# A change to a kernel

A Trainium2 kernel in Tile for eight cores. Each change is traced through the code before it is run; then its result is given, and at the end why.

## The inputs

From the reference program:

~~~python
kernel_name = 'mk_macaron_d1_jaxref_r8_64c3c9'
_drawn_inputs = setup_float32
def setup_float32(seed: int=0):
    np.random.seed(seed)
    _w = jnp.asarray
    def _L0_attn_setup():
        import jax, jax.numpy as jnp
        import numpy as np
        import math
        DIM = 128
        HEADS = 16
        DIM_K = DIM // HEADS
        SEQ = 256
        def _rope_tables(seq_len, dim):
            pos = jnp.arange(seq_len, dtype=jnp.float32)[:, None]
            freqs = jnp.exp(jnp.arange(0, dim, 2, dtype=jnp.float32) * (-math.log(10000.0) / dim))
            ang = pos * freqs
            return (jnp.cos(ang), jnp.sin(ang))
        def _apply_rope(x, cos, sin):
            even = x[..., ::2]
            odd = x[..., 1::2]
            return jnp.concatenate([even * cos - odd * sin, even * sin + odd * cos], axis=-1)
        key = jax.random.key(0)
        ks = jax.random.split(key, 6)
        B, S, D = (2, SEQ, DIM)
        scale = 1.0 / math.sqrt(D)
        return {'x': jax.random.normal(ks[0], (B, S, D), dtype=jnp.float32), 'wq': jax.random.normal(ks[1], (D, D), dtype=jnp.float32) * scale, 'wk': jax.random.normal(ks[2], (D, D), dtype=jnp.float32) * scale, 'wv': jax.random.normal(ks[3], (D, D), dtype=jnp.float32) * scale, 'wo_w': jax.random.normal(ks[4], (D, D), dtype=jnp.float32) * scale, 'wo_b': jax.random.normal(ks[5], (D,), dtype=jnp.float32) * 0.01}
    _L0_attn_in = _L0_attn_setup()
    def _L0_ffn_setup():
        import jax, jax.numpy as jnp
        import numpy as np
        E = 16
        K = 4
        B, S, H, I = (4, 128, 128, 256)
        key = jax.random.key(0)
        k0, k1, k2, k3 = jax.random.split(key, 4)
        scale = 0.02
        return {'hidden_states': jax.random.normal(k0, (B, S, H), jnp.float32), 'router_w': jax.random.normal(k1, (H, E), jnp.float32) * scale, 'router_b': jnp.zeros((E,), jnp.float32), 'w1': jax.random.normal(k2, (E, H, I), jnp.float32) * scale, 'b1': jnp.zeros((E, I), jnp.float32), 'w2': jax.random.normal(k3, (E, I, H), jnp.float32) * scale, 'b2': jnp.zeros((E, H), jnp.float32)}
    _L0_ffn_in = _L0_ffn_setup()
    _d = {'L0_attn_x': _L0_attn_in['x'], 'L0_attn_wq': _L0_attn_in['wq'], 'L0_attn_wk': _L0_attn_in['wk'], 'L0_attn_wv': _L0_attn_in['wv'], 'L0_attn_wo_w': _L0_attn_in['wo_w'], 'L0_attn_wo_b': _L0_attn_in['wo_b'], 'L0_ffn_router_w': _L0_ffn_in['router_w'], 'L0_ffn_router_b': _L0_ffn_in['router_b'], 'L0_ffn_w1': _L0_ffn_in['w1'], 'L0_ffn_b1': _L0_ffn_in['b1'], 'L0_ffn_w2': _L0_ffn_in['w2'], 'L0_ffn_b2': _L0_ffn_in['b2']}
    _x0 = _d['L0_attn_x']
    _d['L0_attn_x'] = jax.random.normal(jax.random.fold_in(jax.random.key(0), 1), (1, 2048, 128), dtype=_x0.dtype)
    del _x0
    return _d
def setup_float32(seed=0):
    import zlib
    import numpy as np
    out = dict(_drawn_inputs(seed))
    spreads = {'L0_ffn_router_b': (0.0, 0.1), 'L0_ffn_b1': (0.0, 0.8), 'L0_ffn_b2': (0.0, 0.1)}
    factors = {'L0_attn_wo_b': 4.698, 'L0_ffn_w1': 2.998, 'L0_ffn_w2': 2.694}
    for name, (base, spread) in spreads.items():
        noise = np.random.default_rng([zlib.crc32(name.encode()), seed]).standard_normal(out[name].shape)
        drawn = base * np.exp(spread * noise) if base else spread * noise
        out[name] = jnp.asarray(drawn.astype(out[name].dtype))
    for name, factor in factors.items():
        out[name] = (out[name] * factor).astype(out[name].dtype)
    return out
def setup_inputs():
    return {k: jnp.asarray(v).astype(jnp.bfloat16) for k, v in setup_float32(0).items()}
~~~

## The kernel

This version passes the check below.

~~~python
import math
import ml_dtypes
import numpy as np
import concourse.bass as bass
from concourse import mybir
BF = mybir.dt.bfloat16
F32 = mybir.dt.float32
U32 = mybir.dt.uint32
ALU = mybir.AluOpType
ACTF = mybir.ActivationFunctionType
AX = mybir.AxisListType
E, I, H = 16, 256, 128
NH, DK = 16, 8
KC = 128 + NH * 9
GROUPS = [list(range(8))]
NP_BF = ml_dtypes.bfloat16
def input_shard_spec():
    return {"L0_attn_x": (None, ("core_a", "core_b", "hbm"), None)}
def _rope_table():
    pos = np.arange(2048, dtype=np.float32)[:, None]
    freqs = np.exp(np.arange(0, 128, 2, dtype=np.float32) * (-math.log(10000.0) / 128)).astype(np.float32)
    ang = (pos * freqs).astype(np.float32)
    cos, sin = np.cos(ang), np.sin(ang)
    out = np.zeros((8, 128, 2, 256), np.float32)
    for r in range(8):
        for t in range(2):
            rows = r * 256 + 2 * np.arange(128) + t
            for half in range(2):
                out[r, half * 64:(half + 1) * 64, 0, t * 128:(t + 1) * 128] = cos[rows].T
                out[r, half * 64:(half + 1) * 64, 1, t * 128:(t + 1) * 128] = sin[rows].T
    return out.reshape(8, 128, 512)
def _consts():
    ident = np.eye(128, dtype=np.float32)
    mask = np.zeros((128, 4), np.float32)
    mask[np.arange(128), (np.arange(128) // 8) % 4] = 1.0
    iota = np.tile(np.arange(16, dtype=np.uint32), (128, 4)).view(np.float32)
    return np.concatenate([ident, mask, iota], axis=1)
def kernel(tc, ins, outs):
    nc = tc.nc
    x_in = ins["L0_attn_x"]
    rope_dram = nc.inline_tensor(_rope_table(), name="rope_tab")
    const_dram = nc.inline_tensor(_consts(), name="const_tab")
    ind_dram = nc.inline_tensor(np.repeat(np.eye(16), 128, axis=1).astype(NP_BF), name="ind_tab")
    from contextlib import ExitStack
    with ExitStack() as ctx:
        P = ctx.enter_context(tc.sbuf_pool(name="persist", bufs=1))
        W = ctx.enter_context(tc.sbuf_pool(name="work", bufs=2))
        HB = ctx.enter_context(tc.sbuf_pool(name="hid", bufs=6))
        SM = ctx.enter_context(tc.sbuf_pool(name="small", bufs=4))
        PB = ctx.enter_context(tc.sbuf_pool(name="probs", bufs=4))
        PS = ctx.enter_context(tc.psum_pool(name="ps", bufs=3))
        PA = ctx.enter_context(tc.psum_pool(name="pa", bufs=1))
        x_bf = P.tile([128, 2, H], BF, name="x_bf")
        cst = P.tile([128, 196], F32, name="cst")
        ident = cst[:, 0:128]
        maskj = cst[:, 128:132]
        iota4 = cst[:, 132:196].bitcast(U32).rearrange("p (j e) -> p j e", j=4)
        b1p = P.tile([128, I], BF, name="b1p")
        ind = P.tile([128, 16 * 128], BF, name="ind")
        warm = P.tile([128, 512], BF, name="warm")
        econ = P.tile([128, 3], F32, name="econ")
        nhalf = P.tile([128, 1], F32, name="nhalf")
        w1 = [P.tile([128, 4, I], BF, name=f"w1_{j}") for j in range(4)]
        w2 = [P.tile([128, 4, I], BF, name=f"w2_{j}") for j in range(4)]
        rw = P.tile([128, E], BF, name="rw")
        rb = P.tile([128, E], BF, name="rb")
        b2r = P.tile([16, H], BF, name="b2r")
        wraw = P.tile([128, 4, 128], BF, name="wraw")
        wob = P.tile([128, H], BF, name="wob")
        rope = P.tile([128, 2, 256], F32, name="rope")
        nc.vector.memset(warm[:], 0.0)
        nc.vector.memset(b1p[:], 0.0)
        nc.vector.memset(ind[:], 0.0)
        nc.gpsimd.memset(nhalf[:], -0.5)
        nc.gpsimd.memset(econ[:], math.e)
        def load_w1(j, eng):
            eng.dma_start(out=w1[j][:], in_=ins["L0_ffn_w1"][4 * j:4 * j + 4, :, :].rearrange("e h i -> h e i"))
        def load_w2(j, eng):
            eng.dma_start(out=w2[j][:], in_=ins["L0_ffn_w2"][4 * j:4 * j + 4, :, :].rearrange("e (p c) h -> p e (c h)", c=2))
        def row(ap, n):
            return ap.rearrange("(o e) -> o e", o=1).broadcast_to([128, n])
        pid = nc.partition_id()
        nc.sync.dma_start(out=x_bf[:], in_=x_in[0, :, :].rearrange("(p t) h -> p t h", t=2))
        nc.scalar.dma_start(out=cst[:], in_=const_dram[:, :])
        load_w1(0, nc.sync)
        nc.scalar.dma_start(out=b1p[0:16, :], in_=ins["L0_ffn_b1"][:, :])
        nc.sync.dma_start(out=rw[:], in_=ins["L0_ffn_router_w"][:, :])
        nc.scalar.dma_start(out=ind[0:16, :], in_=ind_dram[:, :])
        nc.sync.dma_start(out=rb[:], in_=row(ins["L0_ffn_router_b"][:], E))
        nc.scalar.preload_act_table(ACTF.Gelu)
        load_w1(1, nc.sync)
        load_w2(0, nc.sync)
        nc.sync.dma_start(out=b2r[:], in_=ins["L0_ffn_b2"][:, :])
        load_w1(2, nc.sync)
        load_w2(1, nc.sync)
        load_w1(3, nc.sync)
        load_w2(2, nc.sync)
        load_w2(3, nc.sync)
        nc.scalar.dma_start(out=wraw[:, 0, :], in_=ins["L0_attn_wq"][:, :])
        nc.scalar.dma_start(out=wraw[:, 1, :], in_=ins["L0_attn_wk"][:, :])
        nc.sync.dma_start(out=wraw[:, 2, :], in_=ins["L0_attn_wv"][:, :])
        nc.sync.dma_start(out=wraw[:, 3, :], in_=ins["L0_attn_wo_w"][:, :])
        nc.sync.dma_start(out=rope[:].rearrange("p a b -> p (a b)"), in_=rope_dram[bass.ds(pid, 1), :, :].rearrange("o p f -> (o p) f"))
        nc.sync.dma_start(out=wob[:], in_=row(ins["L0_attn_wo_b"][:], H))
        pool_slot = [nc.gpsimd.compute_val((nc.gpsimd.partition_id() + (i + 1)) % 8) if False else (nc.gpsimd.partition_id() + (i + 1)) % 8 for i in range(7)]
        wps = PS.tile([128, 512], F32, tag="sc", name="wps")
        for _ in range(7):
            nc.tensor.matmul(wps[:], lhsT=warm[:, 0:128], rhs=warm[:], start=True, stop=True)
        identb = P.tile([128, 128], BF, name="identb")
        def ln_stats(src):
            st = SM.tile([128, 6], F32, tag="st", name="st")
            nc.vector.bn_stats(out=st[:], in_=src)
            mv = SM.tile([128, 2], F32, tag="mv", name="mv")
            nc.vector.bn_aggr(out=mv[:], in_=st[:])
            rs = SM.tile([128, 1], F32, tag="rs", name="rs")
            ve = SM.tile([128, 1], F32, tag="ve", name="ve")
            nc.vector.tensor_scalar_add(ve[:], mv[:, 1:2], 1e-5)
            nc.gpsimd.tensor_tensor(out=rs[:], in0=ve[:], in1=nhalf[:], op=ALU.pow)
            return mv, rs
        def ln_apply(src, dst, mv, rs):
            nc.vector.tensor_scalar(out=dst, in0=src, scalar1=mv[:, 0:1], scalar2=rs[:], op0=ALU.subtract, op1=ALU.mult)
        rwf = P.tile([128, E], F32, name="rwf")
        class Moe:
            def __init__(self, t, xs, nm):
                self.t, self.xs, self.nm = t, xs, f"{nm}{t}"
                self.early = nm == "a"
                self.hT = {}
                self.hp = {}
                self.xT = P.tile([128, H], BF, name=f"xT{self.nm}")
            def pre(self):
                mv, rs = ln_stats(self.xs)
                yield
                xn = W.tile([128, H], F32, tag="xn", name="xn")
                ln_apply(self.xs, xn[:], mv, rs)
                ch = PA.tile([128, 512], F32, tag=f"pa{self.t}", name="ch")
                pt, pl, pc, pb = ch[:, 0:128], ch[:, 128:144], ch[0:16, 144:272], ch[:, 272:400]
                nc.tensor.transpose(out=pt, in_=xn[:], identity=ident)
                nc.vector.tensor_copy(out=self.xT[:], in_=pt)
                xTf = W.tile([128, H], F32, tag="xTf", name="xTf")
                if self.early:
                    nc.scalar.copy(out=xTf[:], in_=pt)
                else:
                    nc.vector.tensor_copy(out=xTf[:], in_=pt)
                yield
                nc.tensor.matmul(pl, lhsT=xTf[:], rhs=rwf[:], start=True, stop=True)
                lg = SM.tile([128, E], F32, tag="lg", name="lg")
                nc.vector.tensor_tensor(out=lg[:], in0=pl, in1=rb[:], op=ALU.add)
                v8 = SM.tile([128, 8], F32, tag="v8", name="v8")
                nc.vector.max(out=v8[:], in_=lg[:])
                z = SM.tile([128, 3], F32, tag="z", name="z")
                nc.vector.tensor_tensor(out=z[:], in0=v8[:, 1:4], in1=v8[:, 0:1].broadcast_to([128, 3]), op=ALU.subtract)
                ez = P.tile([128, 4], F32, name=f"ez{self.nm}")
                nc.gpsimd.memset(ez[:, 0:1], 1.0)
                nc.gpsimd.tensor_tensor(out=ez[:, 1:4], in0=econ[:], in1=z[:], op=ALU.pow)
                i8 = SM.tile([128, 8], U32, tag="i8", name="i8")
                nc.vector.max_index(out=i8[:], in_max=v8[:], in_values=lg[:])
                eq = SM.tile([128, 4, E], F32, tag="eq", name="eq")
                nc.vector.tensor_tensor(out=eq[:], in0=iota4, in1=i8[:, 0:4].unsqueeze(2).broadcast_to([128, 4, E]), op=ALU.is_equal)
                ssum = SM.tile([128, 1], F32, tag="ssum", name="ssum")
                nc.vector.tensor_reduce(out=ssum[:], in_=ez[:], axis=AX.X, op=ALU.add)
                eqw = SM.tile([128, 4, E], F32, tag="eqw", name="eqw")
                nc.vector.tensor_tensor(out=eqw[:], in0=eq[:], in1=ez[:].unsqueeze(2).broadcast_to([128, 4, E]), op=ALU.mult)
                ri = SM.tile([128, 1], F32, tag="ri", name="ri")
                nc.vector.reciprocal(out=ri[:], in_=ssum[:])
                em = SM.tile([128, E], F32, tag="em", name="em")
                nc.vector.tensor_reduce(out=em[:], in_=eqw[:].rearrange("p j e -> p e j"), axis=AX.X, op=ALU.add)
                self.cw = P.tile([128, E], F32, name=f"cw{self.nm}")
                nc.vector.tensor_scalar(out=self.cw[:], in0=em[:], scalar1=ri[:], scalar2=0.5, op0=ALU.mult, op1=ALU.mult)
                yield
                nc.tensor.transpose(out=pc, in_=self.cw[:], identity=ident)
                cT = SM.tile([16, 128], BF, tag="cT", name="cT")
                nc.vector.tensor_copy(out=cT[:], in_=pc)
                yield
                nc.tensor.matmul(pb, lhsT=cT[:], rhs=b2r[:], start=True, stop=True)
                self.acc = [P.tile([128, H], F32, name=f"acc{self.nm}_{k}") for k in range(2)]
                nc.vector.tensor_tensor(out=self.acc[0][:], in0=pb, in1=self.xs, op=ALU.add)
                self.po = PA.tile([128, 2, 2, H], F32, tag=f"pa{self.t}", name="po")
                yield
            def bias(self, u):
                hp = PS.tile([128, 2, 4, 128], F32, tag="sc", name="hp")
                for c in range(2):
                    nc.tensor.matmul(hp[:, c, :, :], lhsT=b1p[:].rearrange("e (p c) -> e c p", c=2)[:, c, :],
                                     rhs=ind[:, u * 512:(u + 1) * 512], start=True, stop=True, skip_group_check=True)
                self.hp[u] = hp
            def l1(self, u):
                if u not in self.hp:
                    self.bias(u)
                hp = self.hp.pop(u)
                for c in range(2):
                    for ee in range(4):
                        wt = w1[u][:, ee, :].rearrange("h (p c) -> h c p", c=2)
                        nc.tensor.matmul(hp[:, c, ee, :], lhsT=wt[:, c, :], rhs=self.xT[:], start=False, stop=True,
                                         skip_group_check=True)
                hT = HB.tile([128, 2, 4, 128], BF, tag="hT", name="hT")
                nc.scalar.activation(out=hT[:].rearrange("p c e n -> p (c e n)"), in_=hp[:].rearrange("p c e n -> p (c e n)"), func=ACTF.Gelu)
                self.hT[u] = hT
            def l2(self, u):
                hT = self.hT.pop(u)
                for k in range(2):
                    po = self.po[:, k, :, :]
                    for e2 in range(2):
                        ee = 2 * k + e2
                        for c in range(2):
                            nc.tensor.matmul(po[:, e2, :], lhsT=hT[:, c, ee, :], rhs=w2[u][:, ee, c * 128:(c + 1) * 128],
                                             start=(c == 0), stop=(c == 1))
                    for e2 in range(2):
                        e = 4 * u + 2 * k + e2
                        if e == 1:
                            nc.vector.tensor_scalar(out=self.acc[1][:], in0=po[:, e2, :], scalar1=self.cw[:, e:e + 1], scalar2=None, op0=ALU.mult)
                        else:
                            nc.vector.scalar_tensor_tensor(out=self.acc[e2][:], in0=po[:, e2, :], scalar=self.cw[:, e:e + 1], in1=self.acc[e2][:],
                                                           op0=ALU.mult, op1=ALU.add)
            def final(self, dst):
                nc.vector.tensor_tensor(out=dst, in0=self.acc[0][:], in1=self.acc[1][:], op=ALU.add)
        def step(g, n=1):
            for _ in range(n):
                next(g, None)
        wT = P.tile([128, 6, 128], BF, name="wT")
        def prep_weights():
            pw = PS.tile([128, 4, 128], BF, tag="sc", name="pw")
            for i in range(4):
                nc.tensor.transpose(out=pw[:, i, :], in_=wraw[:, i, :], identity=identb[:])
            yield
            for i in range(2):
                pt = pw[:, i, :].rearrange("p (e two) -> p two e", two=2)
                for half in range(2):
                    nc.scalar.copy(out=wT[:, 2 * i, 64 * half:64 * half + 64], in_=pt[:, half, :])
                nc.scalar.mul(wT[:, 2 * i + 1, 0:64], pt[:, 1, :], -1.0)
                nc.scalar.copy(out=wT[:, 2 * i + 1, 64:128], in_=pt[:, 0, :])
            nc.scalar.copy(out=wT[:, 4:6, :], in_=pw[:, 2:4, :])
        x1 = [P.tile([128, H], F32, name=f"x1_{t}") for t in range(2)]
        kv_own = [P.tile([128, KC], BF, name=f"kv_own{t}") for t in range(2)]
        kv_rem = [P.tile([128, 8, KC], BF, name=f"kv_rem{t}") for t in range(2)]
        kv_ord = [P.tile([128, 7, KC], BF, name=f"kv_ord{t}") for t in range(2)]
        qm = P.tile([128, 2, 4, 128], BF, name="qm")
        for t in range(2):
            nc.gpsimd.memset(kv_own[t][:, 128:KC], 1.0)
        def heads(ap, d):
            return ap.rearrange("p (h d) -> p h d", h=NH)
        def qkv(t, cc):
            mv, rs = ln_stats(x1[t][:])
            xn = W.tile([128, H], BF, tag="xnb", name="xnb")
            ln_apply(x1[t][:], xn[:], mv, rs)
            ps = PS.tile([128, 2, 512], F32, tag="sc", name="qkvps")
            pt = ps[:, 0, 0:64].bitcast(BF)
            pk = ps[:, 0, 128:384].rearrange("p (a n) -> p a n", a=2)
            pv_ = ps[:, 0, 384:512]
            pq = ps[:, 1, 0:256].rearrange("p (a n) -> p a n", a=2)
            nc.tensor.transpose(out=pt, in_=xn[:], identity=identb[:])
            xT2 = W.tile([128, H], BF, tag="xT2", name="xT2")
            nc.vector.tensor_copy(out=xT2[:], in_=pt)
            yield
            for ab in range(2):
                nc.tensor.matmul(pk[:, ab, :], lhsT=wT[:, 2 + ab, :], rhs=xT2[:], start=True, stop=True)
            nc.tensor.matmul(pv_, lhsT=xT2[:], rhs=wT[:, 4, :], start=True, stop=True)
            for ab in range(2):
                nc.tensor.matmul(pq[:, ab, :], lhsT=wT[:, ab, :], rhs=xT2[:], start=True, stop=True)
            nc.scalar.copy(out=heads(kv_own[t][:, 128:KC], 9)[:, :, 0:8], in_=heads(pv_, 8))
            t1 = W.tile([128, 2, 128], F32, tag="t1", name="t1")
            nc.vector.tensor_tensor(out=t1[:], in0=pk, in1=rope[:, :, t * 128:(t + 1) * 128], op=ALU.mult)
            nc.vector.tensor_tensor(out=kv_own[t][:, 0:128], in0=t1[:, 0, :], in1=t1[:, 1, :], op=ALU.add)
            recv = cc.sems[t]
            inc = cc.remote_dma_broadcast_einops(kv_rem[t][:], kv_own[t][:], remote_sem=recv, repeat="R p f -> S p R f")
            cc.wait_inc(recv, inc, acquire=[kv_rem[t][:]])
            t2 = W.tile([128, 2, 128], F32, tag="t2", name="t2")
            nc.vector.tensor_tensor(out=t2[:], in0=pq, in1=rope[:, :, t * 128:(t + 1) * 128], op=ALU.mult)
            qT = W.tile([128, 128], BF, tag="qT", name="qT")
            nc.vector.tensor_tensor(out=qT[:], in0=t2[:, 0, :], in1=t2[:, 1, :], op=ALU.add)
            for j in range(4):
                nc.vector.tensor_scalar(out=qm[:, t, j, :], in0=qT[:], scalar1=maskj[:, j:j + 1], scalar2=None, op0=ALU.mult)
            yield
        def reorder(t):
            for i in range(7):
                nc.gpsimd.tensor_copy(out=kv_ord[t][:, i, :], in_=kv_rem[t][:, bass.ds(pool_slot[i], 1), :].rearrange("p o f -> p (o f)"))
        scale = 1.0 / math.sqrt(DK)
        att = [P.tile([128, H], BF, name=f"att{t}") for t in range(2)]
        x2 = [P.tile([128, H], F32, name=f"x2_{t}") for t in range(2)]
        xw = [P.tile([128, H], F32, name=f"xw_{t}") for t in range(2)]
        class Attn:
            lag = []
            def __init__(self, qt):
                self.qt = qt
                self.pv = PA.tile([128, NH, 9], F32, tag=f"pa{qt}", name="pv")
                self.n = 0
            def half(self, src):
                half, kT, vv = self.n % 2, src[:, 0:128], heads(src[:, 128:KC], 9)
                first, last = self.n == 0, self.n == 31
                self.n += 1
                sc = PS.tile([128, 2, 4, 128], F32, tag="sc", name="sc")
                for gg in range(2):
                    g = 2 * half + gg
                    nc.tensor.matmul(sc[:, gg, :, :], lhsT=kT[32 * g:32 * g + 32, :], rhs=qm[32 * g:32 * g + 32, self.qt, :, :], start=True, stop=True)
                pr = PB.tile([128, 8, 128], BF, tag="pr", name="pr")
                nc.scalar.activation(out=pr[:], in_=sc[:].rearrange("p a b c -> p (a b) c"), func=ACTF.Exp, scale=scale)
                def pv():
                    for hh in range(8):
                        h = 8 * half + hh
                        nc.tensor.matmul(self.pv[:, h, :], lhsT=pr[:, hh, :], rhs=vv[:, h, :], start=(first and hh == 0), stop=(last and hh == 7), skip_group_check=True)
                Attn.lag.append(pv)
                while len(Attn.lag) > 2:
                    Attn.lag.pop(0)()
            @staticmethod
            def drain():
                while Attn.lag:
                    Attn.lag.pop(0)()
        def post(qt, at):
            pv = at.pv
            rc = SM.tile([128, NH], F32, tag="rc", name="rc")
            nc.vector.reciprocal(out=rc[:], in_=pv[:, :, 8])
            nc.vector.tensor_tensor(out=heads(att[qt][:], 8), in0=pv[:, :, 0:8], in1=rc[:].unsqueeze(2).broadcast_to([128, NH, DK]), op=ALU.mult)
            yield
            ps = PA.tile([128, 512], F32, tag=f"pa{qt}", name="wops")
            pt, po = ps[:, 0:64].bitcast(BF), ps[:, 64:192]
            nc.tensor.transpose(out=pt, in_=att[qt][:], identity=identb[:])
            aT = W.tile([128, H], BF, tag="aT", name="aT")
            nc.vector.tensor_copy(out=aT[:], in_=pt)
            yield
            nc.tensor.matmul(po, lhsT=aT[:], rhs=wT[:, 5, :], start=True, stop=True)
            nc.vector.tensor_tensor(out=x2[qt][:], in0=po, in1=xw[qt][:], op=ALU.add)
            yield
        ET = mybir.EngineType
        ctx.enter_context(tc.manual_schedule(engines={ET.PE, ET.Activation, ET.Pool, ET.SP}))
        mA, mB = (Moe(t, x_bf[:, t, :], "a") for t in range(2))
        gA, gB = mA.pre(), mB.pre()
        mA.bias(0)
        mA.bias(1)
        step(gA)
        step(gB)
        step(gA)
        step(gB)
        nc.vector.tensor_copy(out=rwf[:], in_=rw[:])
        mA.l1(0)
        step(gA)
        mA.l1(1)
        step(gB)
        nc.vector.tensor_copy(out=identb[:], in_=ident)
        mA.l1(2)
        mA.l1(3)
        mB.l1(0)
        step(gA)
        mB.bias(1)
        step(gA)
        mA.l2(0)
        mB.l1(1)
        step(gB)
        mA.l2(1)
        step(gB)
        mB.l1(2)
        pw = prep_weights()
        mA.l2(2)
        mB.l1(3)
        mA.l2(3)
        step(pw)
        mA.final(x1[0][:])
        step(pw)
        with tc.collective(replica_groups=GROUPS, shared_outs=[kv_rem[0][:], kv_rem[1][:]], sems=2) as cc:
            qA, qB = (qkv(t, cc) for t in range(2))
            mB.l2(0)
            mB.l2(1)
            step(qA)
            mB.l2(2)
            step(qA)
            mB.l2(3)
            mB.final(x1[1][:])
            a0 = Attn(0)
            a0.half(kv_own[0])
            a0.half(kv_own[0])
            step(qB)
            reorder(0)
            step(qB)
            reorder(1)
        for t in range(2):
            nc.vector.tensor_tensor(out=xw[t][:], in0=x1[t][:], in1=wob[:], op=ALU.add)
        for i in range(7):
            a0.half(kv_ord[0][:, i, :])
            a0.half(kv_ord[0][:, i, :])
        a0.half(kv_own[1])
        a0.half(kv_own[1])
        for i in range(7):
            a0.half(kv_ord[1][:, i, :])
            a0.half(kv_ord[1][:, i, :])
        a1 = Attn(1)
        mA, mB = (Moe(t, x2[t][:], "b") for t in range(2))
        def rest(m, t, at):
            yield from post(t, at)
            yield from m.pre()
        rA, rB = rest(mA, 0, a0), rest(mB, 1, a1)
        srcs = [kv_own[0][:], kv_own[1][:]] + [kv_ord[t][:, i, :] for t in range(2) for i in range(7)]
        for i, src in enumerate(srcs):
            a1.half(src)
            a1.half(src)
            if i >= 1:
                step(rA)
        for _ in rA:
            pass
        mA.bias(0)
        Attn.drain()
        mA.l1(0)
        y = [P.tile([128, H], BF, name=f"y{t}") for t in range(2)]
        yall = P.tile([128, 8, 2, H], BF, name="yall")
        with tc.collective(replica_groups=GROUPS, shared_outs=[yall[:]], sems=2) as cc:
            def send(t):
                inc = cc.remote_dma_broadcast_einops(yall[:, :, t, :], y[t][:], remote_sem=cc.sems[t], repeat="R p f -> S p R f")
                cc.wait_inc(cc.sems[t], inc, acquire=[yall[:, :, t, :]])
            step(rB)
            mA.l1(1)
            step(rB)
            mA.l2(0)
            step(rB)
            mA.l1(2)
            step(rB)
            mA.l2(1)
            mA.l1(3)
            step(rB)
            mA.l2(2)
            mB.bias(0)
            mB.l1(0)
            step(rB)
            mA.l2(3)
            mB.l1(1)
            mB.l1(2)
            step(rB)
            mA.final(y[0][:])
            send(0)
            step(rB)
            mB.l2(0)
            mB.l1(3)
            mB.l2(1)
            mB.l2(2)
            mB.l2(3)
            mB.final(y[1][:])
            send(1)
        nc.sync.dma_start(out=outs[0][0, :, :].rearrange("(r p t) h -> p r (t h)", r=8, t=2), in_=yall[:].rearrange("p r t h -> p r (t h)"))
~~~

## The check

Each version is built for the chip and then run in the instruction-level simulator with its race detector on. The run must end, and the outputs must be finite and agree with the reference within bounds. A version can fail by a data race, a semaphore race, a deadlock, NaN or inf, wrong values, a read of memory that it has not written, or a refusal by the build. The simulator fills memory that was never written with NaN and refuses most reads of bytes that still belong to an earlier tile. Tile gives a tile its slot at its first write; tiles of one tag take their slots in the order in which the code first writes them, while other ready work may be reordered; a deadlock over slots is found when the kernel is built.

## Change 1, to the kernel above

~~~diff
--- before.py
+++ after.py
@@ -1,5 +1,4 @@
 import math
-import ml_dtypes
 import numpy as np
 import concourse.bass as bass
 from concourse import mybir
@@ -13,7 +12,6 @@
 NH, DK = 16, 8
 KC = 128 + NH * 9
 GROUPS = [list(range(8))]
-NP_BF = ml_dtypes.bfloat16
 def input_shard_spec():
     return {"L0_attn_x": (None, ("core_a", "core_b", "hbm"), None)}
 def _rope_table():
@@ -40,7 +38,6 @@
     x_in = ins["L0_attn_x"]
     rope_dram = nc.inline_tensor(_rope_table(), name="rope_tab")
     const_dram = nc.inline_tensor(_consts(), name="const_tab")
-    ind_dram = nc.inline_tensor(np.repeat(np.eye(16), 128, axis=1).astype(NP_BF), name="ind_tab")
     from contextlib import ExitStack
     with ExitStack() as ctx:
         P = ctx.enter_context(tc.sbuf_pool(name="persist", bufs=1))
@@ -56,7 +53,7 @@
         maskj = cst[:, 128:132]
         iota4 = cst[:, 132:196].bitcast(U32).rearrange("p (j e) -> p j e", j=4)
         b1p = P.tile([128, I], BF, name="b1p")
-        ind = P.tile([128, 16 * 128], BF, name="ind")
+        ind = [P.tile([128, 4, 128], BF, name=f"ind{u}") for u in range(4)]
         warm = P.tile([128, 512], BF, name="warm")
         econ = P.tile([128, 3], F32, name="econ")
         nhalf = P.tile([128, 1], F32, name="nhalf")
@@ -70,7 +67,6 @@
         rope = P.tile([128, 2, 256], F32, name="rope")
         nc.vector.memset(warm[:], 0.0)
         nc.vector.memset(b1p[:], 0.0)
-        nc.vector.memset(ind[:], 0.0)
         nc.gpsimd.memset(nhalf[:], -0.5)
         nc.gpsimd.memset(econ[:], math.e)
         def load_w1(j, eng):
@@ -85,7 +81,6 @@
         load_w1(0, nc.sync)
         nc.scalar.dma_start(out=b1p[0:16, :], in_=ins["L0_ffn_b1"][:, :])
         nc.sync.dma_start(out=rw[:], in_=ins["L0_ffn_router_w"][:, :])
-        nc.scalar.dma_start(out=ind[0:16, :], in_=ind_dram[:, :])
         nc.sync.dma_start(out=rb[:], in_=row(ins["L0_ffn_router_b"][:], E))
         nc.scalar.preload_act_table(ACTF.Gelu)
         load_w1(1, nc.sync)
@@ -96,13 +91,15 @@
         load_w1(3, nc.sync)
         load_w2(2, nc.sync)
         load_w2(3, nc.sync)
-        nc.scalar.dma_start(out=wraw[:, 0, :], in_=ins["L0_attn_wq"][:, :])
-        nc.scalar.dma_start(out=wraw[:, 1, :], in_=ins["L0_attn_wk"][:, :])
+        for u in range(4):
+            nc.scalar.copy(out=ind[u][:], in_=ident[:, 4 * u:4 * u + 4].unsqueeze(2).broadcast_to([128, 4, 128]))
+        nc.sync.dma_start(out=wraw[:, 0, :], in_=ins["L0_attn_wq"][:, :])
+        nc.sync.dma_start(out=wraw[:, 1, :], in_=ins["L0_attn_wk"][:, :])
         nc.sync.dma_start(out=wraw[:, 2, :], in_=ins["L0_attn_wv"][:, :])
         nc.sync.dma_start(out=wraw[:, 3, :], in_=ins["L0_attn_wo_w"][:, :])
         nc.sync.dma_start(out=rope[:].rearrange("p a b -> p (a b)"), in_=rope_dram[bass.ds(pid, 1), :, :].rearrange("o p f -> (o p) f"))
         nc.sync.dma_start(out=wob[:], in_=row(ins["L0_attn_wo_b"][:], H))
-        pool_slot = [nc.gpsimd.compute_val((nc.gpsimd.partition_id() + (i + 1)) % 8) if False else (nc.gpsimd.partition_id() + (i + 1)) % 8 for i in range(7)]
+        pool_slot = [(nc.gpsimd.partition_id() + (i + 1)) % 8 for i in range(7)]
         wps = PS.tile([128, 512], F32, tag="sc", name="wps")
         for _ in range(7):
             nc.tensor.matmul(wps[:], lhsT=warm[:, 0:128], rhs=warm[:], start=True, stop=True)
@@ -127,12 +124,12 @@
                 self.hT = {}
                 self.hp = {}
                 self.xT = P.tile([128, H], BF, name=f"xT{self.nm}")
-            def pre(self):
+            def pre(self, ps):
                 mv, rs = ln_stats(self.xs)
                 yield
                 xn = W.tile([128, H], F32, tag="xn", name="xn")
                 ln_apply(self.xs, xn[:], mv, rs)
-                ch = PA.tile([128, 512], F32, tag=f"pa{self.t}", name="ch")
+                ch = ps or PA.tile([128, 512], F32, tag=f"pa{self.t}", name="ch")
                 pt, pl, pc, pb = ch[:, 0:128], ch[:, 128:144], ch[0:16, 144:272], ch[:, 272:400]
                 nc.tensor.transpose(out=pt, in_=xn[:], identity=ident)
                 nc.vector.tensor_copy(out=self.xT[:], in_=pt)
@@ -174,13 +171,12 @@
                 nc.tensor.matmul(pb, lhsT=cT[:], rhs=b2r[:], start=True, stop=True)
                 self.acc = [P.tile([128, H], F32, name=f"acc{self.nm}_{k}") for k in range(2)]
                 nc.vector.tensor_tensor(out=self.acc[0][:], in0=pb, in1=self.xs, op=ALU.add)
-                self.po = PA.tile([128, 2, 2, H], F32, tag=f"pa{self.t}", name="po")
                 yield
             def bias(self, u):
                 hp = PS.tile([128, 2, 4, 128], F32, tag="sc", name="hp")
                 for c in range(2):
                     nc.tensor.matmul(hp[:, c, :, :], lhsT=b1p[:].rearrange("e (p c) -> e c p", c=2)[:, c, :],
-                                     rhs=ind[:, u * 512:(u + 1) * 512], start=True, stop=True, skip_group_check=True)
+                                     rhs=ind[u][:], start=True, stop=True, skip_group_check=True)
                 self.hp[u] = hp
             def l1(self, u):
                 if u not in self.hp:
@@ -196,20 +192,19 @@
                 self.hT[u] = hT
             def l2(self, u):
                 hT = self.hT.pop(u)
-                for k in range(2):
-                    po = self.po[:, k, :, :]
-                    for e2 in range(2):
-                        ee = 2 * k + e2
-                        for c in range(2):
-                            nc.tensor.matmul(po[:, e2, :], lhsT=hT[:, c, ee, :], rhs=w2[u][:, ee, c * 128:(c + 1) * 128],
-                                             start=(c == 0), stop=(c == 1))
-                    for e2 in range(2):
-                        e = 4 * u + 2 * k + e2
-                        if e == 1:
-                            nc.vector.tensor_scalar(out=self.acc[1][:], in0=po[:, e2, :], scalar1=self.cw[:, e:e + 1], scalar2=None, op0=ALU.mult)
-                        else:
-                            nc.vector.scalar_tensor_tensor(out=self.acc[e2][:], in0=po[:, e2, :], scalar=self.cw[:, e:e + 1], in1=self.acc[e2][:],
-                                                           op0=ALU.mult, op1=ALU.add)
+                po = PA.tile([128, 4, H], F32, tag=f"pa{u % 2}", name="po")
+                for ee in range(4):
+                    for c in range(2):
+                        nc.tensor.matmul(po[:, ee, :], lhsT=hT[:, c, ee, :], rhs=w2[u][:, ee, c * 128:(c + 1) * 128],
+                                         start=(c == 0), stop=(c == 1))
+                for ee in range(4):
+                    e = 4 * u + ee
+                    acc = self.acc[ee % 2]
+                    if e == 1:
+                        nc.vector.tensor_scalar(out=acc[:], in0=po[:, ee, :], scalar1=self.cw[:, e:e + 1], scalar2=None, op0=ALU.mult)
+                    else:
+                        nc.vector.scalar_tensor_tensor(out=acc[:], in0=po[:, ee, :], scalar=self.cw[:, e:e + 1], in1=acc[:],
+                                                       op0=ALU.mult, op1=ALU.add)
             def final(self, dst):
                 nc.vector.tensor_tensor(out=dst, in0=self.acc[0][:], in1=self.acc[1][:], op=ALU.add)
         def step(g, n=1):
@@ -231,8 +226,8 @@
         x1 = [P.tile([128, H], F32, name=f"x1_{t}") for t in range(2)]
         kv_own = [P.tile([128, KC], BF, name=f"kv_own{t}") for t in range(2)]
         kv_rem = [P.tile([128, 8, KC], BF, name=f"kv_rem{t}") for t in range(2)]
-        kv_ord = [P.tile([128, 7, KC], BF, name=f"kv_ord{t}") for t in range(2)]
-        qm = P.tile([128, 2, 4, 128], BF, name="qm")
+        kv_ord = [[P.tile([128, KC], BF, name=f"kv_ord{t}_{i}") for i in range(7)] for t in range(2)]
+        qm = [P.tile([128, 4, 128], BF, name=f"qm{t}") for t in range(2)]
         for t in range(2):
             nc.gpsimd.memset(kv_own[t][:, 128:KC], 1.0)
         def heads(ap, d):
@@ -267,11 +262,11 @@
             qT = W.tile([128, 128], BF, tag="qT", name="qT")
             nc.vector.tensor_tensor(out=qT[:], in0=t2[:, 0, :], in1=t2[:, 1, :], op=ALU.add)
             for j in range(4):
-                nc.vector.tensor_scalar(out=qm[:, t, j, :], in0=qT[:], scalar1=maskj[:, j:j + 1], scalar2=None, op0=ALU.mult)
+                nc.vector.tensor_scalar(out=qm[t][:, j, :], in0=qT[:], scalar1=maskj[:, j:j + 1], scalar2=None, op0=ALU.mult)
             yield
         def reorder(t):
             for i in range(7):
-                nc.gpsimd.tensor_copy(out=kv_ord[t][:, i, :], in_=kv_rem[t][:, bass.ds(pool_slot[i], 1), :].rearrange("p o f -> p (o f)"))
+                nc.gpsimd.tensor_copy(out=kv_ord[t][i][:], in_=kv_rem[t][:, bass.ds(pool_slot[i], 1), :].rearrange("p o f -> p (o f)"))
         scale = 1.0 / math.sqrt(DK)
         att = [P.tile([128, H], BF, name=f"att{t}") for t in range(2)]
         x2 = [P.tile([128, H], F32, name=f"x2_{t}") for t in range(2)]
@@ -289,7 +284,7 @@
                 sc = PS.tile([128, 2, 4, 128], F32, tag="sc", name="sc")
                 for gg in range(2):
                     g = 2 * half + gg
-                    nc.tensor.matmul(sc[:, gg, :, :], lhsT=kT[32 * g:32 * g + 32, :], rhs=qm[32 * g:32 * g + 32, self.qt, :, :], start=True, stop=True)
+                    nc.tensor.matmul(sc[:, gg, :, :], lhsT=kT[32 * g:32 * g + 32, :], rhs=qm[self.qt][32 * g:32 * g + 32, :, :], start=True, stop=True)
                 pr = PB.tile([128, 8, 128], BF, tag="pr", name="pr")
                 nc.scalar.activation(out=pr[:], in_=sc[:].rearrange("p a b c -> p (a b) c"), func=ACTF.Exp, scale=scale)
                 def pv():
@@ -303,14 +298,14 @@
             def drain():
                 while Attn.lag:
                     Attn.lag.pop(0)()
-        def post(qt, at):
+        def post(qt, at, ps):
             pv = at.pv
             rc = SM.tile([128, NH], F32, tag="rc", name="rc")
             nc.vector.reciprocal(out=rc[:], in_=pv[:, :, 8])
             nc.vector.tensor_tensor(out=heads(att[qt][:], 8), in0=pv[:, :, 0:8], in1=rc[:].unsqueeze(2).broadcast_to([128, NH, DK]), op=ALU.mult)
             yield
-            ps = PA.tile([128, 512], F32, tag=f"pa{qt}", name="wops")
-            pt, po = ps[:, 0:64].bitcast(BF), ps[:, 64:192]
+            ps = ps or PA.tile([128, 512], F32, tag=f"pa{qt}", name="wops")
+            pt, po = ps[:, 400:464].bitcast(BF), ps[:, 272:400]
             nc.tensor.transpose(out=pt, in_=att[qt][:], identity=identb[:])
             aT = W.tile([128, H], BF, tag="aT", name="aT")
             nc.vector.tensor_copy(out=aT[:], in_=pt)
@@ -321,7 +316,7 @@
         ET = mybir.EngineType
         ctx.enter_context(tc.manual_schedule(engines={ET.PE, ET.Activation, ET.Pool, ET.SP}))
         mA, mB = (Moe(t, x_bf[:, t, :], "a") for t in range(2))
-        gA, gB = mA.pre(), mB.pre()
+        gA, gB = mA.pre(None), mB.pre(None)
         mA.bias(0)
         mA.bias(1)
         step(gA)
@@ -338,13 +333,13 @@
         mA.l1(3)
         mB.l1(0)
         step(gA)
+        step(gA)
+        step(gB)
         mB.bias(1)
-        step(gA)
+        step(gB)
         mA.l2(0)
         mB.l1(1)
-        step(gB)
         mA.l2(1)
-        step(gB)
         mB.l1(2)
         pw = prep_weights()
         mA.l2(2)
@@ -372,20 +367,21 @@
         for t in range(2):
             nc.vector.tensor_tensor(out=xw[t][:], in0=x1[t][:], in1=wob[:], op=ALU.add)
         for i in range(7):
-            a0.half(kv_ord[0][:, i, :])
-            a0.half(kv_ord[0][:, i, :])
+            a0.half(kv_ord[0][i])
+            a0.half(kv_ord[0][i])
         a0.half(kv_own[1])
         a0.half(kv_own[1])
         for i in range(7):
-            a0.half(kv_ord[1][:, i, :])
-            a0.half(kv_ord[1][:, i, :])
+            a0.half(kv_ord[1][i])
+            a0.half(kv_ord[1][i])
         a1 = Attn(1)
         mA, mB = (Moe(t, x2[t][:], "b") for t in range(2))
         def rest(m, t, at):
-            yield from post(t, at)
-            yield from m.pre()
+            ps = PS.tile([128, 512], F32, tag="sc", name="chain") if t else None
+            yield from post(t, at, ps)
+            yield from m.pre(ps)
         rA, rB = rest(mA, 0, a0), rest(mB, 1, a1)
-        srcs = [kv_own[0][:], kv_own[1][:]] + [kv_ord[t][:, i, :] for t in range(2) for i in range(7)]
+        srcs = [kv_own[0][:], kv_own[1][:]] + [kv_ord[t][i][:] for t in range(2) for i in range(7)]
         for i, src in enumerate(srcs):
             a1.half(src)
             a1.half(src)
@@ -397,11 +393,11 @@
         Attn.drain()
         mA.l1(0)
         y = [P.tile([128, H], BF, name=f"y{t}") for t in range(2)]
-        yall = P.tile([128, 8, 2, H], BF, name="yall")
-        with tc.collective(replica_groups=GROUPS, shared_outs=[yall[:]], sems=2) as cc:
+        yall = [P.tile([128, 8, H], BF, name=f"yall{t}") for t in range(2)]
+        with tc.collective(replica_groups=GROUPS, shared_outs=[yall[0][:], yall[1][:]], sems=2) as cc:
             def send(t):
-                inc = cc.remote_dma_broadcast_einops(yall[:, :, t, :], y[t][:], remote_sem=cc.sems[t], repeat="R p f -> S p R f")
-                cc.wait_inc(cc.sems[t], inc, acquire=[yall[:, :, t, :]])
+                inc = cc.remote_dma_broadcast_einops(yall[t][:], y[t][:], remote_sem=cc.sems[t], repeat="R p f -> S p R f")
+                cc.wait_inc(cc.sems[t], inc, acquire=[yall[t][:]])
             step(rB)
             mA.l1(1)
             step(rB)
@@ -430,4 +426,5 @@
             mB.l2(3)
             mB.final(y[1][:])
             send(1)
-        nc.sync.dma_start(out=outs[0][0, :, :].rearrange("(r p t) h -> p r (t h)", r=8, t=2), in_=yall[:].rearrange("p r t h -> p r (t h)"))
+        for t in range(2):
+            nc.sync.dma_start(out=outs[0][0, :, :].rearrange("(r p t) h -> t p r h", r=8, t=2)[t], in_=yall[t][:])
~~~

### Trace

1. The hunks, in order.
   - The `ml_dtypes` import, `NP_BF` and `ind_dram` go.
   - `ind` becomes four tiles [128,4,128], and its memset and its DMA go.
   - Four `nc.scalar.copy` fill `ind[u]` from `ident`, and the `wraw` 0 and 1 loads move to the SP queue.
   - `pool_slot` loses a dead branch.
   - `pre(ps)` may use a given PSUM tile.
   - `self.po` goes, and `l2` allocates `po` [128,4,H] on `pa{u % 2}`.
   - `kv_ord` and `qm` become lists.
   - `post(qt, at, ps)` moves its PSUM columns.
   - The last two early `gB` steps move before `mA.l2(0)`.
   - `rest` takes a `sc` tile "chain" for t=1.
   - `yall` becomes two tiles, sent and stored separately.

2. Removed names: `NP_BF` served only `ind_dram`, and `ind_dram` only the removed DMA. `(...) if False else X` always gave X, so `pool_slot` is the same. Closed.

3. Does `ind[u]` hold the old bytes? The old row e had ones in columns 128e to 128e+127, and rows 16 to 127 were zero. The new value is `ind[u][p, ee, n] = ident[p, 4u+ee]`. For u=0, ee=0 only p=0 is 1; for u=2, ee=1 only p=9; for u=3, ee=3 only p=15. Columns stop at 15, so rows 16 to 127 come out zero on all partitions, and the removed memset is not missed. The copy reads fp32 SBUF with a step of 0 and writes bf16 SBUF, which ScalarE may do. `cst` is filled by a DMA issued earlier, and Tile orders the copy after it. The rhs [128,4,128] fits `hp[:, c, :, :]`, 512 fp32, one bank. The Trainium skill on ScalarE says cheap functions such as copy are in every table set, so the Gelu preload is no obstacle.

4. `wraw` loads: the first reader is `prep_weights`, and Tile places its wait on the DMA whichever queue issues it. Nothing on SP ahead of these loads waits on compute. Closed.

5. `l2` and its bank. `po` is 4×128×4 = 2048 bytes, one bank. Matmuls run ee=0 c=0 (start), c=1, then ee=1 with start, and so on. Does the start for ee=1 damage ee=0? The Trainium skill on PSUM says `first_mm` clears bits over the bank, not data, and ee=0 has had both its matmuls by then. Its data stays. The DVE reads are written after all eight matmuls, and same-bank accesses by two engines within a tile are serialized. For accumulators, e=0 goes to acc[0] (seeded by `pre`), e=1 writes acc[1] first, e=2 to acc[0], e=3 to acc[1]. `ee % 2` equals the old `e2`, so the sums are the same.

6. Tags `pa0` and `pa1` in phase a, each with one slot. Steps of `gA` before `mA.l2(0)`: two, one after `mA.l1(0)`, then two in the moved block, five in all, which are all five yields. `gB`: two, one after `mA.l1(1)`, then one before and one after `mB.bias(1)`, also five. So every access to `ch` on pa0 and pa1 is emitted before `mA.l2(0)` writes pa0 and `mA.l2(1)` writes pa1. Would an unfinished `ch` B have blocked? It would, since PE is in program order, but the moved steps close this. After that `mA.l2(2)` takes pa0, `mA.l2(3)` pa1, `mB.l2(0)` pa0, up to `mB.l2(3)` on pa1. Each awaits only DVE reads whose operands (`cw`, `acc`) already exist.

7. `hT` has six slots. Written before `mA.l2(0)`: A0 to A3 and B0, five. B1 is sixth. `mB.l1(2)` is seventh and needs A0, whose readers in `mA.l2(0)` precede it on PE. Closed.

8. Attention and the pa tags. `a0.pv` takes pa0 after `mB.l2(2)`'s `po`, and `a1.pv` takes pa1 after `mB.l2(3)`'s. At i=0 of the a1 loop two halves push out a0's two lagged `pv` calls, so `post(0)` at i=1 sees a complete pa0. `wops` and then `ch` follow on pa0. rA needs 3+5 = 8 steps and gets up to 15 plus a drain loop. Then `mA.l2(0)` writes pa0 after `ch` is done.

9. pa1 in phase b: `Attn.drain()` emits a1's last matmuls, and rB step 1 emits the `rc` and `att` reads. `mA.l2(1)` writes pa1 only after steps 1 to 4. No later rB access uses pa1, as t=1 uses `chain`. No cycle.

10. `chain` in the `sc` tag (3 slots of 4 KiB, two banks each). The `tile()` call comes at rB step 1, but the slot is taken at the transpose in step 2. It is kept through step 8, while PE must write, in order, hpA2, hpA3, hpB0, hpB1 and hpB2 between steps 3 and 8. Is there a cycle? If slots went strictly by rotation, hpB0 would come to chain's slot while chain's later PE accesses stand behind it. The Tile scheduler takes slots from a free pool, however, so the other two slots serve: hpA2 takes the one freed by the Gelu of hp0, hpA3 the one of hp1, hpB0 the one of hpA2. Each freeing Gelu is issued earlier on ACT and needs only earlier matmuls. At most one `hp` is open between bias and `l1` there, so two slots suffice. This is the riskiest place, closed by the free-pool rule.

11. Columns within `chain`: `post` uses 400:464 as bf16 (128 elements) and 272:400; `pre` uses 0:128, 128:144, 144:272 and 272:400. The largest end is 464, within 512. `pb` rewrites 272:400 after `x2` has read `po`, ordered through the same tile. No accumulation stays open when another start clears bits. For `wops` on pa0 the same columns fit. `ps or PA.tile(...)` gives the tile for t=1 and a new one for None.

12. rB steps counted in the second collective: eight calls. Step 5 writes `xT` before `mB.l1(0)`; step 8 writes `acc` before `mB.l2(0)`; step 6 writes `cw`. Closed.

13. Lists. `qm[t][:, j, :]` is written for both t, and the read `qm[self.qt][32g:32g+32, :, :]` is [32,4,128]. lhsT starts at the same partition. `kv_ord[t][i][:]` is [128,272], as the copy's source is. `a0.half(kv_ord[0][i])` slices a tile, as `kv_own` is sliced already. Sizes match the old totals.

14. `yall[t]` is [128,8,128], the form `kv_rem` has. Each send has its own semaphore, `cc.sems[0]` or `cc.sems[1]`, with one `wait_inc` each. The output view "t p r h"[t] is [128,8,128], with row 256r+2p+t. For r=7, p=127, t=1 this is 2047. The two DMAs write even and odd rows, which are disjoint, and cover all 2048. The row mapping agrees with `(p t)` on load.

15. Forecast: no fault followed through to failure. The riskiest access is the long hold of `chain` in `sc`; slots drawn from a free pool, with two left for `hp`, close it. What remains is the chance that slots rotate strictly, which would end in a deadlock at build. A pass is expected.

Verdict before the run: it passes the check (chance of passing: 82 in 100).

### Result

The version passed the check.

## Why change 1 passed

A near version deadlocked:

~~~text
concourse.bass_interp.DeadlockException: Deadlock detected!
Tile po_415 (needed by I-416, InstMatmult from kernel.py::198) is waiting for a slot of tag 'pa1' of pool 'pa' (bufs=1); all of that tag's slots are held by ch_265.
If the tiles on a line above must be live at the same time, raise bufs= for their tag or give some of them another tag.
Core 0, ins I-417, InstMatmult from kernel.py::198 deadlocked waiting for instruction I-416, InstMatmult from kernel.py::198 to start in instruction I-417
Core 0, ins I-418, InstMatmult from kernel.py::198 deadlocked waiting for instruction I-417, InstMatmult from kernel.py::198 to start in instruction I-418
[cut]
~~~

From that version to this one:

~~~diff
--- before.py
+++ after.py
@@ -334,11 +334,11 @@
         mB.l1(0)
         step(gA)
+        step(gA)
+        step(gB)
         mB.bias(1)
-        step(gA)
+        step(gB)
         mA.l2(0)
         mB.l1(1)
-        step(gB)
         mA.l2(1)
-        step(gB)
         mB.l1(2)
         pw = prep_weights()
~~~

`l2` no longer writes a tile of its own token half. It allocates `po` on `pa{u % 2}`, so `mA.l2(1)` writes tag `pa1`, whose one slot (`bufs=1`) B's `ch` holds until its last reader is done. PE is under `manual_schedule`, so it keeps the written order.

The near version steps `gB` three times before `mA.l2(0)`, and once more before `mA.l2(1)`. The fifth step, with `nc.tensor.matmul(pb, ...)` into `ch`, stands behind `mA.l2(1)`. The first matmul of `mA.l2(1)` needs the slot, and the slot is freed only after the `pb` matmul that stands behind it. The message says so: `po_415` waits for `pa1`, held by `ch_265`. That `ch_265` is B's tile follows from the code: `ch` takes tag `pa{self.t}`, and only B has `t` = 1.

Here `step(gB)` stands before and after `mB.bias(1)`. With the earlier three this makes five, so every access to `ch` is written before `mA.l2(0)`. That `ch` still holds the one slot comes from the message; that a slot is freed only after all accesses to its tile is Tile's rule; the PE order comes from the code.

Before the change, `self.po` used `pa{self.t}`, so A never touched `pa1`.

In phase b, `chain` on `sc` plays the part of B's `ch`, so `mA.l2(1)` waits only for `pv`, which the first step of `rB` reads out. The deadlock is found while building, so nothing reaches a chip.

The trace in hindsight. The forecast was right. Step 6 decided it: it counts five steps each for `gA` and `gB` before `mA.l2(0)`, and says that an unfinished `ch` of B would have blocked; the near run shows exactly that.



Recounted: five `hp` writes fall between steps 3 and 8 of `rB` (A2, A3, B0, B1, B2), and the eighth step holds the `pb` matmul.

The result settles the doubt left in steps 10 and 15, that strict rotation of the `sc` slots would bring `hp` of B0 to the slot of `chain`: the build found no such cycle. It settles nothing about speed on a chip, which was not run.

To carry over. When a change moves a PSUM tile onto a one-slot tag that another generator's tile also uses, count that generator's steps and check that its last access is written before the new tile's first write on an engine kept in program order.
